# A change to a kernel

A Trainium2 kernel in raw Bass. Each change is traced through the code before it is run; then its result is given, and at the end why.

## The inputs

From the reference program:

~~~python
kernel_name = 'mk_gnn_ffn_d2_gnn_r8_9377a1'
~~~

The reference program's inputs, by name, type and shape:

~~~text
x: float32 [6250, 256]
src: int32 [100000]
dst: int32 [100000]
edge_weight: float32 [100000]
L0_gnn_w_nbr: float32 [256, 256]
L0_gnn_w_own: float32 [256, 256]
L0_gnn_bias: float32 [256]
L0_ffn_Wr: float32 [256, 8]
L0_ffn_br: float32 [8]
L0_ffn_ln_g: float32 [8, 256]
L0_ffn_ln_b: float32 [8, 256]
L0_ffn_W1: float32 [8, 256, 1024]
L0_ffn_b1: float32 [8, 1024]
L0_ffn_W2: float32 [8, 1024, 256]
L0_ffn_b2: float32 [8, 256]
L1_gnn_W: float32 [3, 256, 256]
L1_gnn_b: float32 [3, 256]
L1_gnn_gamma: float32 [3, 256]
L1_gnn_beta: float32 [3, 256]
L1_ffn_W_fx: float32 [256, 512]
L1_ffn_b_fx: float32 [512]
L1_ffn_W_x: float32 [256, 512]
L1_ffn_b_x: float32 [512]
L1_ffn_W_slice: float32 [64, 64]
L1_ffn_b_slice: float32 [64]
L1_ffn_W_q: float32 [64, 64]
L1_ffn_W_k: float32 [64, 64]
L1_ffn_W_v: float32 [64, 64]
L1_ffn_W_out: float32 [512, 256]
L1_ffn_b_out: float32 [256]
L1_ffn_temperature: float32 [1, 8, 1, 1]
~~~

## The kernel

This version passes the check below. Parts that the changes do not touch are left out, as marked.

~~~python
from contextlib import ExitStack
import concourse.bass as bass
from concourse import mybir
P = 128
F32 = mybir.dt.float32
I32 = mybir.dt.int32
U32 = mybir.dt.uint32
ALU = mybir.AluOpType
ACT = mybir.ActivationFunctionType
AX = mybir.AxisListType
EPS = 1e-5
N = 6250
D = 256
KD = D // P
NT = -(-N // P)
LAST = N - (NT - 1) * P
TG = 7
NG = NT // TG
# ... lines 19 to 28 left out
OH = 4
# ... lines 30 to 41 left out
LAYERS = 3
# ... lines 43 to 93 left out
def build(nc, ins, out, dram):
    with ExitStack() as top:
        def sb(name, shape, dt=F32, ctx=top):
            return ctx.enter_context(nc.sbuf_tensor(name, shape, dt))
        def pb(name, ctx, shape=(P, 512), dt=F32):
# ... lines 99 to 103 left out
        with ExitStack() as g:
            c.update(
# ... lines 106 to 109 left out
                dinv=sb("dinv", [P, NT], F32, g), late=sb("late", [P, 1], I32, g), apart=sb("apart", [P, 1], I32, g),
                unsorted=sb("unsorted", [P, 1], F32, g),
                mv=sb("mv", [P, NT, 2], F32, g), rs=sb("rs", [P, NT], F32, g),
            )
            c["ring"] = gather_ring(dram["table"], sem)
            c.update(s_clear=sem("a_clear"), s_x2=sem("a_x2"), s_hd=sem("a_hd"))
# ... lines 116 to 127 left out
        c["X"] = c["ACC"][:, :, 0:D]
        slices(nc, ins, out, c, sb, pb, sem)
def order_edges(nc, ins, dram, c, sb, pb, sem):
    full = P - 1
    rest = E - full * EF
    with ExitStack() as ctx:
# ... lines 134 to 164 left out
        with ExitStack() as pc, nc.Block() as block:
# ... lines 166 to 175 left out
            def _(v):
# ... lines 177 to 183 left out
                v.tensor_reduce(nfalls[:, :], falls[:, :], AX.X, ALU.add).then_inc(s_v, 1)
# ... lines 185 to 209 left out
def sort_edges(nc, ins, dram, t, rows, sem):
# ... lines 211 to 214 left out
    pos_i, number, cnt, tot, off, before, now, stage, pW, pC, dst_i, ones = (t[k] for k in (
        "pos_i", "number", "cnt", "tot", "off", "before", "now", "stage", "pW", "pC", "dst_i", "ones"))
# ... lines 217 to 219 left out
    with nc.Block() as block:
# ... lines 221 to 255 left out
        def _(v):
# ... lines 257 to 269 left out
            with v.Fori(0, BK) as b:
                v.tensor_scalar(mask[:, :], bkt[:, :], number[:, bass.ds(b, 1)], None, ALU.is_equal).then_inc(s_cnt, 1)
                v.wait_ge(s_cnt, b * 2 + 1)
                v.tensor_reduce(cnt[:, bass.ds(b, 1)], mask[:, :], AX.X, ALU.add).then_inc(s_cnt, 1)
# ... lines 274 to 318 left out
def prepare(nc, ins, dram, c, sb, pb, sem):
# ... lines 320 to 322 left out
    with ExitStack() as ctx:
# ... lines 324 to 348 left out
        stat = sb("stat_p", [P, NT, 6], F32, ctx)
        sd = sb("sd_p", [P, NT], F32, ctx)
# ... lines 351 to 379 left out
        def _(act):
# ... lines 381 to 383 left out
            act.dma_start(c["X"][:, 0:NT - 1, :], x[0:(NT - 1) * P, :].rearrange("(t p) d -> p t d", p=P)).then_inc(s_x, 16)
            act.dma_start(c["X"][0:LAST, NT - 1, :], x[(NT - 1) * P:N, :]).then_inc(s_x, 16)
            act.wait_ge(s_mv, NT)
            act.activation(sd[:, :], c["mv"][:, :, 1], ACT.Sqrt, bias=c["eps"][:, 0:1]).then_inc(s_sd, 1)
# ... lines 388 to 402 left out
        def _(v):
# ... lines 404 to 407 left out
            v.memset(c["X"][:, NT - 1, :], 0.0).then_inc(s_clear, 1)
            v.memset(c["eps"][:, :], EPS)
# ... lines 410 to 435 left out
            for t in range(NT):
                v.bn_stats(stat[:, t, :], c["X"][:, t, :]).then_inc(s_stat, 1)
            v.wait_ge(s_stat, NT)
            for t in range(NT):
                v.bn_aggr(c["mv"][:, t, :], stat[:, t, :]).then_inc(s_mv, 1)
            v.wait_ge(s_sd, 1)
            v.reciprocal(c["rs"][:, :], sd[:, :])
# ... lines 443 to 461 left out
            v.tensor_reduce(nlate[:, :], seen[:, :], AX.X, ALU.add).then_inc(s_out, 1)
# ... lines 463 to 481 left out
    r.update(rows=sb(f"rows_{name}", [P, R, AW], F32, ctx), now=sb(f"now_{name}", [P, R], I32, ctx),
             hot=sb(f"hot_{name}", [P, OH, P], F32, ctx))
# ... lines 484 to 519 left out
def steps_vector(nc, c, r, v, psum, width, layer, bodies=(0, NB), between=None):
    acc = c["ACC"][:, :, :].rearrange("p t d -> p (t d)")
# ... lines 522 to 549 left out
def steps_scale(nc, c, r, act, layer, bodies=(0, NB), between=None):
    with act.Fori(*bodies) as i:
        landed = [act.snap((layer * NB + i) * (16 * Q * U // R) + 16 * Q * (n + 1)) for n in range(U // R)]
        col = act.snap(i * U)
        for u in range(U):
# ... lines 555 to 557 left out
            act.activation(r["rows"][:, u % R, 0:D], r["rows"][:, u % R, 0:D], ACT.Copy,
                           scale=c["step_w"][:, bass.ds(col + u, 1)]).then_inc(r["s_scaled"], 1)
# ... lines 560 to 569 left out
def run_scale(c, r, act, layer, between):
    for s in range(STEPS):
# ... lines 572 to 574 left out
        act.activation(r["rows"][:, x, 0:D], r["rows"][:, x, 0:D], ACT.Copy,
                       scale=c["step_w"][:, s:s + 1]).then_inc(r["s_scaled"], 1)
# ... lines 577 to 593 left out
def run_vector(nc, c, r, v, psum, width, layer, between):
    acc = c["ACC"][:, :, :].rearrange("p t d -> p (t d)")
# ... lines 596 to 615 left out
def first_layer(nc, ins, dram, c, sb, pb, sem):
    with ExitStack() as ctx:
        w = sb("w_both", [P, KD, 2 * D], F32, ctx)
        bias = sb("bias_a", [P, D], F32, ctx)
        xn = sb("xn_a", [P, TG, D], F32, ctx)
        xt = sb("xt_a", [P, TG, D], F32, ctx)
# ... lines 622 to 633 left out
        with ExitStack() as pc, nc.Block() as block:
            turn_of = [u % 3 if u < TG - 1 else 1 for u in range(TG)]
            pT = [pb(f"pT_a{k}", pc) for k in range(2)]
# ... lines 637 to 639 left out
            def _(sp):
                sp.dma_start(w[:, :, 0:D], ins["L0_gnn_w_nbr"].rearrange("(k p) d -> p k d", p=P)).then_inc(s_w, 16)
                sp.dma_start(w[:, :, D:2 * D], ins["L0_gnn_w_own"].rearrange("(k p) d -> p k d", p=P)).then_inc(s_w, 16)
                sp.dma_start(bias[:, :], ins["L0_gnn_bias"].rearrange("(o d) -> o d", o=1).to_broadcast([P, D])).then_inc(s_w, 16)
# ... lines 644 to 653 left out
            def _(v):
                v.memset(zero[:, :], 0.0).then_inc(s_zero, 1)
                def normalised(t, slot):
                    v.tensor_scalar(xn[:, slot, :], c["X"][:, t, :], c["mv"][:, t, 0:1] if isinstance(t, int) else c["mv"][:, bass.ds(t, 1), 0],
                                    c["rs"][:, t:t + 1] if isinstance(t, int) else c["rs"][:, bass.ds(t, 1)],
                                    ALU.subtract, ALU.mult).then_inc(s_xn, 1)
                for u in range(TG):
                    normalised(u, u)
                v.wait_ge(s_w, 48)
                def group(g, ahead):
                    for u in range(TG):
                        t = g * TG + u
                        v.wait_ge(s_M, t + 2)
                        v.tensor_tensor(c["ACC"][:, t, 0:D], pO[turn_of[u]][:, 0:D], c["X"][:, t, :], ALU.add).then_inc(s_own, 1)
                        if ahead:
                            normalised(t + TG, u)
                        v.wait_ge(s_own, t + 1)
                        v.tensor_tensor(c["ACC"][:, t, 0:D], c["ACC"][:, t, 0:D], bias[:, :], ALU.add)
# ... lines 672 to 674 left out
                v.memset(c["ACC"][:, :, D:AW], 1.0)
            @block.scalar
            def _(act):
                with act.Fori(0, NG) as g:
                    for u in range(TG + 1):
                        if u < TG:
                            t = g * TG + u
                            act.wait_ge(s_T, t + 1)
                            act.activation(xt[:, u, :], pT[u % 2][:, 0:D], ACT.Copy).then_inc(s_xt, 1)
                        if u > 0:
# ... lines 685 to 687 left out
                            act.activation(h[:, t, :], pN[turn_of[u - 1]][:, 0:D], ACT.Copy).then_inc(s_h, 1)
            @block.tensor
            def _(pe):
                pe.wait_ge(s_w, 48)
                pe.matmul(pN[0][:, 0:P], c["ident"][:, :], c["ident"][:, :], start=True, stop=True).then_inc(s_M, 1)
                def turn(g, u):
                    pe.wait_ge(s_xn, g * TG + (u + 1))
                    wait(pe, s_xt, g * TG + (u - 1 if u else 0))
                    for k in range(KD):
                        mm = pe.transpose(pT[u % 2][:, k * P:(k + 1) * P], xn[:, u, k * P:(k + 1) * P], c["ident"][:, :])
                    mm.then_inc(s_T, 1)
                def group(g):
                    turn(g, 0)
                    for u in range(TG):
# ... lines 702 to 706 left out
                        for n, bank in enumerate((pN[turn_of[u]], pO[turn_of[u]])):
                            for k in range(KD):
                                mm = pe.matmul(bank[:, 0:D], xt[:, u, k * P:(k + 1) * P], w[:, k, n * D:(n + 1) * D],
# ... lines 710 to 723 left out
def first_steps(nc, ins, dram, c, moe, sb, pb, sem):
    with ExitStack() as ctx:
        ring_tiles(c["ring"], "r", sb, ctx)
        b = dict(
# ... lines 728 to 730 left out
            stat=sb("stat_r", [P, TG, 6], F32, ctx), mv=sb("mv_r", [P, TG, 2], F32, ctx),
            sd=sb("sd_r", [P, TG], F32, ctx), rs=sb("rs_r", [P, TG], F32, ctx),
# ... lines 733 to 735 left out
        q = {name: sem(f"r_{name}") for name in (
            "w", "deg", "rows", "stat", "mv", "sd", "rs", "u", "x", "T", "ut", "L", "lg", "top", "zero")}
# ... lines 738 to 744 left out
def token_rows(sp, dram, c, b, q, t, n):
    rows = dram["tokens"].rearrange("(t p) d -> p t d", p=P)
    sp.wait_ge(q["x"], t + n)
    sp.dma_start(rows[:, bass.ds(t, n), :], c["X"][:, bass.ds(t, n), :]).then_inc(q["rows"], 16)
# ... lines 749 to 775 left out
def steps_and_route(nc, ins, dram, c, moe, b, q):
    u1, ut, lg, stat, mv, sd, rs, t8, i8 = (b[k] for k in ("u1", "ut", "lg", "stat", "mv", "sd", "rs", "t8", "i8"))
    psum, pT, pL = b["bank"][0:OH], b["bank"][4:6], b["bank"][6:8]
    r = c["ring"]
    SUMS = STEPS + OH
    with nc.Block() as block:
# ... lines 782 to 798 left out
        def _(pe):
            def turns(i):
                t, n, _ = batch(i)
                for k in range(n):
# ... lines 803 to 805 left out
                    for a in range(KD):
                        mm = pe.transpose(pT[k % 2][:, a * P:(a + 1) * P], u1[:, k, a * P:(a + 1) * P], c["ident"][:, :])
                    mm.then_inc(q["T"], 1)
# ... lines 809 to 828 left out
        def _(act):
            def root(i, k):
                t, n, _ = batch(i)
                act.wait_ge(q["mv"], t * 2 + (k * n + n))
                act.activation(sd[:, 0:n], mv[:, 0:n, 1], ACT.Sqrt, bias=c["eps"][:, 0:1]).then_inc(q["sd"], 1)
            def turned(i):
                t, n, _ = batch(i)
                for k in range(n):
                    act.wait_ge(q["T"], t + (k + 1))
                    act.activation(ut[:, k, :], pT[k % 2][:, 0:D], ACT.Copy).then_inc(q["ut"], 1)
            def between(i, u):
                if u == 4:
                    root(i, 0)
                elif u == 14:
                    root(i, 1)
# ... lines 844 to 847 left out
            act.activation(b["dsd"][:, :], c["ACC"][:, :, D], ACT.Sqrt).then_inc(q["deg"], 1)
            root(None, 0)
            root(None, 1)
            turned(None)
        @block.vector
        def _(v):
            def source(t, k, half):
                return u1[:, k, :] if half else c["ACC"][:, t + k, 0:D]
            def stats(i, half):
# ... lines 857 to 860 left out
                for k in range(n):
                    v.bn_stats(stat[:, k, :], source(t, k, half)).then_inc(q["stat"], 1)
            def aggregates(i, half):
                t, n, _ = batch(i)
                v.wait_ge(q["stat"], t * 2 + (half * n + n))
                settle(v)
                for k in range(n):
                    v.bn_aggr(mv[:, k, :], stat[:, k, :]).then_inc(q["mv"], 1)
            def deviations(i, half):
                _, n, j = batch(i)
                v.wait_ge(q["sd"], j * 2 + (half + 1))
                v.reciprocal(rs[:, 0:n], sd[:, 0:n]).then_inc(q["rs"], 1)
            def normalised(i, half):
                t, n, j = batch(i)
                v.wait_ge(q["rs"], j * 2 + (half + 1))
                for k in range(n):
                    v.tensor_scalar(c["X"][:, t + k, :] if half else u1[:, k, :], source(t, k, half), mv[:, k, 0:1],
                                    rs[:, k:k + 1], ALU.subtract, ALU.mult).then_inc(q["x" if half else "u"], 1)
# ... lines 879 to 896 left out
            def kept(i):
                t, n, _ = batch(i)
                v.wait_ge(q["top"], t * 2 + 2 * n)
                settle(v)
                v.tensor_copy(moe["top"][:, bass.ds(t, n), :], t8[:, 0:n, 0:2])
                v.tensor_copy(moe["idx"][:, bass.ds(t, n), :], i8[:, 0:n, 0:2])
            def between(i, u):
# ... lines 904 to 909 left out
                elif u in (8, 18):
                    normalised(i, u // 18)
# ... lines 912 to 917 left out
                elif u == 30:
                    kept(i)
# ... lines 920 to 924 left out
            for half in range(2):
# ... lines 926 to 928 left out
                normalised(None, half)
# ... lines 930 to 932 left out
            kept(None)
            v.wait_ge(q["deg"], 1)
            v.reciprocal(c["dinv"][:, :], b["dsd"][:, :])
# ... lines 936 to 939 left out
def route_apart(nc, ins, dram, c, moe, b, q):
    u1, ut, wr, br, lg, stat, mv, sd, rs, t8, i8, dsd = (
        b[k] for k in ("u1", "ut", "wr", "br", "lg", "stat", "mv", "sd", "rs", "t8", "i8", "dsd"))
    pT, pL = b["bank"][0:3], b["bank"][3:6]
    with nc.Block() as block:
# ... lines 945 to 954 left out
        def _(v):
            v.memset(b["zero"][:, :, :], 0.0).then_inc(q["zero"], 1)
            v.wait_ge(q["deg"], 1)
            v.reciprocal(c["dinv"][:, :], dsd[:, :])
            v.wait_ge(q["w"], 16 * (2 + 3 * NE))
            def normalise(g, src, dst, r, done):
                for u in range(TG):
                    v.bn_stats(stat[:, u, :], src(u)).then_inc(q["stat"], 1)
                v.wait_ge(q["stat"], r * TG + TG)
                settle(v)
                for u in range(TG):
                    v.bn_aggr(mv[:, u, :], stat[:, u, :]).then_inc(q["mv"], 1)
                v.wait_ge(q["sd"], r + 1)
                v.reciprocal(rs[:, :], sd[:, :]).then_inc(q["rs"], 1)
                v.wait_ge(q["rs"], r + 1)
                for u in range(TG):
                    v.tensor_scalar(dst(u), src(u), mv[:, u, 0:1], rs[:, u:u + 1],
                                    ALU.subtract, ALU.mult).then_inc(done, 1)
            with v.Fori(0, NG) as g:
                normalise(g, lambda u: c["ACC"][:, g * TG + u, 0:D], lambda u: u1[:, u, :], g * 2, q["u"])
                v.wait_ge(q["u"], g * TG + TG)
                normalise(g, lambda u: u1[:, u, :], lambda u: c["X"][:, g * TG + u, :], g * 2 + 1, q["x"])
# ... lines 977 to 992 left out
        def _(act):
            act.activation(dsd[:, :], c["ACC"][:, :, D], ACT.Sqrt).then_inc(q["deg"], 1)
            with act.Fori(0, NG) as g:
                for k in range(2):
                    act.wait_ge(q["mv"], (g * 2 + k) * TG + TG)
                    act.activation(sd[:, :], mv[:, :, 1], ACT.Sqrt, bias=c["eps"][:, 0:1]).then_inc(q["sd"], 1)
                for u in range(TG):
                    act.wait_ge(q["T"], g * TG + u + 1)
                    act.activation(ut[:, u, :], pT[u % 3][:, 0:D], ACT.Copy).then_inc(q["ut"], 1)
        @block.tensor
        def _(pe):
            pe.wait_ge(q["w"], 16 * (2 + 3 * NE))
            def turn(g, u):
# ... lines 1006 to 1008 left out
                for k in range(KD):
                    mm = pe.transpose(pT[u % 3][:, k * P:(k + 1) * P], u1[:, u, k * P:(k + 1) * P], c["ident"][:, :])
                mm.then_inc(q["T"], 1)
# ... lines 1012 to 1023 left out
def place(nc, c, moe, sb, pb, sem):
    with ExitStack() as ctx:
# ... lines 1026 to 1028 left out
        before = sb("before", [P, P], F32, ctx)
# ... lines 1030 to 1072 left out
        def _(v):
# ... lines 1074 to 1092 left out
            then(v.reciprocal(moe["wt"][:, 0, :], den[:, :]))
# ... lines 1094 to 1121 left out
            for k in range(2):
                ins = v.tensor_reduce(posf[:, k, :], mk[:, k, :, :].rearrange("p e t -> p t e"), AX.X, ALU.add)
# ... lines 1124 to 1130 left out
def invert(nc, c, moe, sb, pb, sem):
    COLS = SLOTS // P
    M = 2 * TG
    with ExitStack() as ctx:
# ... lines 1135 to 1143 left out
        rows = sb("rows_i", [P, M, P], F32, ctx)
        cols = sb("cols_i", [P, M, COLS], F32, ctx)
# ... lines 1146 to 1155 left out
        def _(v):
# ... lines 1157 to 1164 left out
            def body(g):
                for n in range(M):
                    k, t = n % 2, g * TG + n // 2
                    wait(v, s_mm, g * M + (n + 1 - M))
# ... lines 1169 to 1174 left out
            v.wait_ge(s_mm, NG * M)
# ... lines 1176 to 1188 left out
        def _(pe):
            def body(g):
                for n in range(M):
                    pe.wait_ge(s_hot, g * M + (n + 1))
                    first = isinstance(g, int) and g == 0 and n == 0
                    last = isinstance(g, int) and g == NG - 1 and n == M - 1
# ... lines 1195 to 1200 left out
def experts(nc, ins, dram, c, moe, sb, pb, sem):
    with ExitStack() as ctx:
# ... lines 1203 to 1221 left out
        pT = pb("pT_e", ctx)
# ... lines 1223 to 1250 left out
        def _(v):
            def inputs(b, q):
# ... lines 1253 to 1257 left out
                for k in range(KD):
                    ins_ = v.tensor_scalar(xe[:, q, k, :], pT[:, k * BR:(k + 1) * BR], prm[:, q, k:k + 1],
# ... lines 1260 to 1278 left out
        def _(act):
# ... lines 1280 to 1282 left out
            def body(i):
                for q in range(2):
                    b = i * 2 + q
                    for j in range(HJ // 2):
                        act.wait_ge(s_mm1, b * (HJ // 2) + j + 1)
                        for n in range(2):
                            k = 2 * j + n
                            a = act.activation(h[:, k, :], pH[j][:, n * BR:(n + 1) * BR], ACT.Gelu,
                                               bias=prm[:, q, 2 * KD + k:2 * KD + k + 1])
# ... lines 1292 to 1294 left out
        def _(pe):
            def turn(b, q):
                pe.wait_ge(s_tok[q], 32)
                for m in range(2):
                    for k in range(KD):
                        mm = pe.transpose(pT[:, k * BR + m * P:k * BR + (m + 1) * P], tok[:, q, m, k * P:(k + 1) * P], c["ident"][:, :])
                mm.then_inc(s_T, 1)
            turn(0, 0)
            def body(i):
                for q in range(2):
# ... lines 1305 to 1315 left out
                    for m in range(2):
                        for k in range(KD):
                            mm = pe.transpose(pT[:, k * BR + m * P:k * BR + (m + 1) * P], tok[:, 1 - q, m, k * P:(k + 1) * P],
# ... lines 1319 to 1372 left out
def dense_doubts(v, c, d, s_ed, s_ix):
# ... lines 1374 to 1396 left out
    v.tensor_reduce(bad[:, 0:1], d["later_f"][:, :], AX.X, ALU.add)
    v.tensor_reduce(bad[:, 1:2], d["dst_f"][:, :], AX.X, ALU.add)
    v.tensor_reduce(bad[:, 3:4], d["seen"][:, :], AX.X, ALU.add).then_inc(s_ix, 1)
# ... lines 1400 to 1404 left out
    v.tensor_reduce(d["bads"][:, :], bad[:, :], AX.X, ALU.add).then_inc(s_ix, 1)
# ... lines 1406 to 1421 left out
def convolutions(nc, ins, dram, c, moe, sb, pb, sem):
    with ExitStack() as ctx:
        w = sb("w_g", [P, LAYERS, KD, D], F32, ctx)
        vec = sb("vec_g", [P, 3, LAYERS, D], F32, ctx)
        b = dict(
            w=w, vec=vec, stat=sb("stat_g", [P, TG, 6], F32, ctx),
            mv=sb("mv_g", [P, TG, 2], F32, ctx), sd=sb("sd_g", [P, TG], F32, ctx), rs=sb("rs_g", [P, TG], F32, ctx),
        )
        q = {name: sem(f"g_{name}") for name in (
            "w", "z", "stat", "mv", "sd", "rs", "zz", "z2", "z3", "xin", "T", "xt", "M", "h", "tab")}
        bank = [pb(f"bank_g{k}", ctx) for k in range(8)]
        b.update(pS=bank[0:OH], pT=bank[4:6], pM=bank[6:8])
        with ExitStack() as own:
            b.update(xin=sb("xin_g", [P, TG, D], F32, own), xt=sb("xt_g", [P, TG, D], F32, own))
            combine(nc, ins, dram, c, moe, b, q, sb, sem)
        d = dict(s_piece=[sem(f"h_piece{k}") for k in range(AB // 2)], s_used=sem("h_used"), s_sum=sem("h_sum"))
        apart = nc.values_load(c["apart"][0:1, 0:1], min_val=0, max_val=1,
                               skip_runtime_bounds_check_because="it is the minimum of 1 and a count")
        with nc.If(apart > 0):
            with ExitStack() as own:
                b.update(z=sb("z_p", [P, TG, D], F32, own), xin=sb("xin_p", [P, TG, D], F32, own),
                         xt=sb("xt_p", [P, TG, D], F32, own))
                ring_tiles(c["ring"], "p", sb, own)
                layers_apart(nc, dram, c, b, q)
        with nc.Else():
            with ExitStack() as own:
                b.update(z=sb("z_h", [P, 2, D], F32, own), xin=sb("xin_h", [P, 2, D], F32, own),
                         xt=sb("xt_h", [P, 2, D], F32, own))
                d.update(rows=sb("rows_h", [P, RG, D], F32, own), hot=sb("hot_h", [P, OH, P], F32, own),
                         piece=sb("piece_h", [P, AB, PC, P], F32, own), bank=bank)
                layers_hybrid(nc, dram, c, b, d, q)
def moments(v, b, q, n, src):
    for u in range(TG):
        v.bn_stats(b["stat"][:, u, :], src(u)).then_inc(q["stat"], 1)
    v.wait_ge(q["stat"], n * TG + TG)
    settle(v)
    for u in range(TG):
        v.bn_aggr(b["mv"][:, u, :], b["stat"][:, u, :]).then_inc(q["mv"], 1)
    v.wait_ge(q["sd"], n + 1)
    v.reciprocal(b["rs"][:, :], b["sd"][:, :]).then_inc(q["rs"], 1)
    v.wait_ge(q["rs"], n + 1)
def nodes_tensor(pe, c, b, q, l):
    w = b["w"]
    def turn(g, u):
        t = g * TG + u
        pe.wait_ge(q["xin"], l * NT + t + 1)
        if u >= 1:
            pe.wait_ge(q["xt"], l * NT + t)
        for k in range(KD):
            mm = pe.transpose(b["pT"][0][:, k * P:(k + 1) * P], b["xin"][:, u, k * P:(k + 1) * P], c["ident"][:, :])
        mm.then_inc(q["T"], 1)
    with pe.Fori(0, NG) as g:
        turn(g, 0)
        for u in range(TG):
            if u + 1 < TG:
                turn(g, u + 1)
            t = g * TG + u
            pe.wait_ge(q["xt"], l * NT + t + 1)
            if u >= 2:
                pe.wait_ge(q["h"], l * NT + t - 1)
            for k in range(KD):
                mm = pe.matmul(b["pM"][u % 2][:, 0:D], b["xt"][:, u, k * P:(k + 1) * P],
                               w[:, l, k, :] if isinstance(l, int) else w[:, bass.ds(l, 1), k, :].rearrange("p o d -> p (o d)"),
                               start=(k == 0), stop=(k == KD - 1))
            mm.then_inc(q["M"], 1)
def nodes_scalar(act, c, b, q, l):
    with act.Fori(0, NG) as g:
        act.wait_ge(q["mv"], l * NT + g * TG + TG)
        act.activation(b["sd"][:, :], b["mv"][:, :, 1], ACT.Sqrt, bias=c["eps"][:, 0:1]).then_inc(q["sd"], 1)
        if not isinstance(l, int):
            for u in range(TG):
                act.wait_ge(q["z3"], (l - 1) * NT + g * TG + u + 1)
                act.activation(b["xin"][:, u, :], b["z"][:, u, :], ACT.Relu).then_inc(q["xin"], 1)
        for u in range(TG + 1):
            if u < TG:
                act.wait_ge(q["T"], l * NT + g * TG + u + 1)
                act.activation(b["xt"][:, u, :], b["pT"][0][:, 0:D], ACT.Copy).then_inc(q["xt"], 1)
            if u > 0:
                t = g * TG + u - 1
                act.wait_ge(q["M"], l * NT + t + 2)
                settle(act)
                act.activation(c["ACC"][:, t, 0:D], b["pM"][(u - 1) % 2][:, 0:D], ACT.Copy,
                               scale=c["dinv"][:, bass.ds(t, 1)]).then_inc(q["h"], 1)
def nodes_sync(sp, dram, c, q, l):
    table = dram["table"].rearrange("(t p) d -> p t d", p=P)
    with sp.Fori(0, NG) as g:
# ... lines 1508 to 1515 stand in the diff
        block = ctx.enter_context(nc.Block())
        @block.sync
        def _(sp):
            tokens = dram["y"][0:2 * NT * P, :].rearrange("(k t p) d -> p k t d", k=2, p=P)
            def load(g):
                for k in range(2):
                    sp.dma_start(got[:, g % 2, k, :, :], tokens[:, k, g * TG:(g + 1) * TG, :]).then_inc(s_got[g % 2], 16)
            load(0)
            sp.dma_start(w[:, :, :, :], ins["L1_gnn_W"].rearrange("l (k p) d -> p l k d", p=P)).then_inc(q["w"], 16)
            for k, name in enumerate(("L1_gnn_b", "L1_gnn_gamma", "L1_gnn_beta")):
                sp.dma_start(vec[:, k, :, :], ins[name].rearrange("(o l) d -> o l d", o=1).to_broadcast([P, LAYERS, D])).then_inc(q["w"], 16)
            load(1)
            table = dram["table"].rearrange("(t p) d -> p t d", p=P)
            x2 = dram["x2"].rearrange("(t p) d -> p t d", p=P)
            for g in range(NG):
                if g + 2 < NG:
                    sp.wait_ge(s_sum, (g + 1) * 2 * TG)
# ... lines 1533 to 1545 stand in the diff
            pe.wait_ge(q["w"], 64)
            pe.matmul(b["pM"][0][:, 0:P], c["ident"][:, :], c["ident"][:, :], start=True, stop=True).then_inc(q["M"], 1)
# ... lines 1548 to 1557 stand in the diff
                        t = g * TG + u
                        if k:
                            v.wait_ge(s_sum, g * 2 * TG + u + 1)
# ... lines 1561 to 1572 stand in the diff
    result_kept(v, c, b, q, t, n)
def result_stats(v, c, b, q, t, n):
    v.wait_ge(q["zz"], t * 3 + n)
    settle(v)
    for k in range(n):
        v.bn_stats(b["stat"][:, k, :], c["ACC"][:, t + k, 0:D]).then_inc(q["zz"], 1)
def result_aggregates(v, b, q, t, n):
    v.wait_ge(q["zz"], t * 3 + 2 * n)
    settle(v)
    for k in range(n):
        v.bn_aggr(b["mv"][:, k, :], b["stat"][:, k, :]).then_inc(q["zz"], 1)
def result_kept(v, c, b, q, t, n):
    v.wait_ge(q["zz"], t * 3 + 3 * n)
    settle(v)
    v.tensor_copy(c["mvx"][:, bass.ds(t, n), :], b["mv"][:, 0:n, :])
def layers_apart(nc, dram, c, b, q):
    z, vec, mv, rs = b["z"], b["vec"], b["mv"], b["rs"]
    r = c["ring"]
    with nc.Block() as block:
        @block.sync
        def _(sp):
            sp.dma_start(c["X"][:, :, :], dram["x2"].rearrange("(t p) d -> p t d", p=P)).then_inc(c["s_x2"], 16)
            with sp.Fori(1, LAYERS) as l:
                nodes_sync(sp, dram, c, q, l)
            sp.wait_ge(q["tab"], 16 * NG * LAYERS)
        @block.gpsimd
        def _(g):
            with g.Fori(0, LAYERS) as l:
                g.wait_ge(q["tab"], l * (16 * NG) + 16 * NG)
                settle(g)
                steps_pool(nc, c, r, g, l + 1, dram["table"])
        @block.tensor
        def _(pe):
            with pe.Fori(1, LAYERS) as l:
                steps_tensor(nc, c, r, pe, b["pS"], D, l)
                nodes_tensor(pe, c, b, q, l)
            steps_tensor(nc, c, r, pe, b["pS"], D, LAYERS)
        @block.scalar
        def _(act):
            with act.Fori(1, LAYERS) as l:
                nodes_scalar(act, c, b, q, l)
            with act.Fori(0, NG) as g:
                act.wait_ge(q["mv"], LAYERS * NT + g * TG + TG)
                act.activation(b["sd"][:, :], mv[:, :, 1], ACT.Sqrt, bias=c["eps"][:, 0:1]).then_inc(q["sd"], 1)
        @block.vector
        def _(v):
            def row(k, l):
                return vec[:, k, bass.ds(l, 1), :].rearrange("p o d -> p (o d)")
            def epilogue(l, g):
                n = l * NG + g
                for u in range(TG):
                    t = g * TG + u
                    v.scalar_tensor_tensor(out=z[:, u, :], in0=c["ACC"][:, t, 0:D], scalar=c["dinv"][:, bass.ds(t, 1)],
                                           in1=row(0, l), op0=ALU.mult, op1=ALU.add).then_inc(q["z"], 1)
                v.wait_ge(q["z"], n * TG + TG)
                moments(v, b, q, n + NG, lambda u: z[:, u, :])
                for u in range(TG):
                    v.scalar_tensor_tensor(out=z[:, u, :], in0=z[:, u, :], scalar=mv[:, u, 0:1], in1=row(1, l),
                                           op0=ALU.subtract, op1=ALU.mult).then_inc(q["z2"], 1)
                for u in range(TG):
                    v.wait_ge(q["z2"], n * TG + u + 1)
                    v.scalar_tensor_tensor(out=z[:, u, :], in0=z[:, u, :], scalar=rs[:, u:u + 1], in1=row(2, l),
                                           op0=ALU.mult, op1=ALU.add).then_inc(q["z3"], 1)
            with v.Fori(1, LAYERS) as l:
                steps_vector(nc, c, r, v, b["pS"], D, l)
                v.wait_ge(r["s_add"], (l + 1) * STEPS + OH)
                settle(v)
                with v.Fori(0, NG) as g:
                    v.wait_ge(q["xin"], l * NT + g * TG)
                    epilogue(l - 1, g)
            steps_vector(nc, c, r, v, b["pS"], D, LAYERS)
            v.wait_ge(r["s_add"], (LAYERS + 1) * STEPS + OH)
            v.wait_ge(c["s_x2"], 16 * NG + 16)
            with v.Fori(0, NG) as g:
                epilogue(LAYERS - 1, g)
                v.wait_ge(q["z3"], (LAYERS - 1) * NT + g * TG + TG)
                for u in range(TG):
                    t = g * TG + u
                    v.scalar_tensor_tensor(out=c["ACC"][:, t, 0:D], in0=z[:, u, :], scalar=0.0, in1=c["X"][:, t, :],
                                           op0=ALU.max, op1=ALU.add).then_inc(q["zz"], 1)
                result_moments(v, c, b, q, g * TG, TG)
def layers_hybrid(nc, dram, c, b, d, q):
    z, vec, xin, xt, stat, mv, sd, rs = (b[k] for k in ("z", "vec", "xin", "xt", "stat", "mv", "sd", "rs"))
    bank = d["bank"]
    pS, pD = bank[0:OH], bank[6:8]
    pT, pM = ([bank[k][:, 0:D], bank[k][:, D:2 * D]] for k in (4, 5))
# ... lines 1659 to 1663 left out
    def dinv(t):
        return c["dinv"][:, t:t + 1]
    def used(l, s):
        return (l - 1) * PIECES + quota(s) // PC
    with nc.Block() as block:
        @block.sync
        def _(sp):
# ... lines 1671 to 1675 left out
            def store(l, k):
# ... lines 1677 to 1680 left out
                sp.dma_start(table[:, t:t + n, :], c["ACC"][:, t:t + n, 0:D]).then_inc(q["tab"], 16)
            def refill(l, a, e):
                table = tables[l].rearrange("(t p) d -> p t d", p=P)
                sp.wait_ge(q["tab"], TAB + 16 * (TILES * (l - 1) + 1 + max(group_of(t) for t in range(a, e))))
                sp.dma_start(c["X"][:, a:e, :], table[:, a:e, :]).then_inc(c["s_hd"], 16)
            def residual(k):
# ... lines 1687 to 1689 left out
                sp.wait_ge(c["s_x2"], 16 * (NG + k))
                sp.dma_start((xin, xt)[k % 2][:, 0:n, :], dram["x2"].rearrange("(t p) d -> p t d", p=P)[:, t:t + n, :]).then_inc(c["s_x2"], 16)
            loaded = 0
            for l in range(1, LAYERS + 1):
                for s in range(S0, STEPS):
# ... lines 1695 to 1697 left out
                    for k, (t, n, at) in enumerate(GROUPS):
                        if l < LAYERS and s == at + 21:
                            store(l, k)
                        if l == LAYERS and s == at - 12:
                            if k == 0:
                                sp.wait_ge(q["M"], LAYERS * NT + 1)
# ... lines 1704 to 1710 left out
                if l < LAYERS:
                    for k, (t, n, at) in enumerate(GROUPS):
                        if at + 21 >= STEPS:
                            store(l, k)
                            if k == TILES - 2:
                                sp.wait_ge(c["s_hd"], 16 * NG + 16 * (8 * (l - 1) + 6))
# ... lines 1717 to 1731 left out
        def _(pe):
            def turns(l, k):
                _, n, _ = GROUPS[k]
                for u in range(n):
                    o = l * NT + FIRST[k] + u
                    pe.wait_ge(q["xin"], o + 1)
                    pe.wait_ge(q["xt"], o - u)
                    for a in range(KD):
                        mm = pe.transpose(pT[u][:, a * P:(a + 1) * P], xin[:, u, a * P:(a + 1) * P], c["ident"][:, :])
                    mm.then_inc(q["T"], 1)
            def products(l, k):
                _, n, _ = GROUPS[k]
                for u in range(n):
                    o = l * NT + FIRST[k] + u
                    pe.wait_ge(q["xt"], o + 1)
                    pe.wait_ge(q["h"], o - u)
                    for a in range(KD):
                        mm = pe.matmul(pM[u], xt[:, u, a * P:(a + 1) * P], b["w"][:, l, a, :],
                                       start=(a == 0), stop=(a == KD - 1))
                    mm.then_inc(q["M"], 1)
            def dense(l, first, last):
                for m in range(first, last):
# ... lines 1754 to 1756 left out
                    if m == 0:
                        pe.wait_ge(c["s_hd"], 16 * NG + (16 * (8 * (l - 2) + 6) if l > 1 else 0))
                    if i == 0 and x == NT - PC and l > 1:
                        pe.wait_ge(c["s_hd"], 16 * NG + 16 * 8 * (l - 1))
                    if x == 0 and o >= 2:
                        pe.wait_ge(d["s_sum"], o - 1)
                    if m % PC == 0 and (n % 2 == 0 or m == 0):
                        pe.wait_ge(d["s_piece"][n % AB // 2], 32 * (n // AB) + (32 if n // 2 * 2 + 1 < LAYERS * PIECES else 16))
                    mm = pe.matmul(pD[o % 2][:, 0:D], d["piece"][:, n % AB, x % PC, :], c["X"][:, ORDER[x // PC] * PC + x % PC, :],
# ... lines 1766 to 1793 left out
        def _(act):
            for l in range(1, LAYERS + 1):
                for k, (t, n, _) in enumerate(GROUPS):
                    o = l * NT + FIRST[k]
                    act.wait_ge(q["mv"], o + n)
                    act.activation(sd[:, 0:n], mv[:, 0:n, 1], ACT.Sqrt, bias=c["eps"][:, 0:1]).then_inc(q["sd"], 1)
                    if l == LAYERS:
                        continue
                    for u in range(n):
                        act.wait_ge(q["z3"], o - NT + u + 1)
                        act.activation(xin[:, u, :], z[:, u, :], ACT.Relu).then_inc(q["xin"], 1)
                    act.wait_ge(q["T"], o + n)
                    for u in range(n):
                        act.activation(xt[:, u, :], pT[u], ACT.Copy).then_inc(q["xt"], 1)
                    act.wait_ge(q["M"], o + n + 1)
                    for u in range(n):
                        act.activation(c["ACC"][:, t + u, 0:D], pM[u], ACT.Copy, scale=dinv(t + u)).then_inc(q["h"], 1)
        @block.vector
        def _(v):
            acc = c["ACC"][:, :, :].rearrange("p t d -> p (t d)")
            def row(k, l):
                return vec[:, k, l - 1, :]
# ... lines 1816 to 1818 left out
            def dense_sum(l, i):
                o = (l - 1) * F + i
                v.wait_ge(d["s_used"], PT * (o + 1))
                v.tensor_tensor(c["ACC"][:, i, 0:D], pD[o % 2][:, 0:D], c["ACC"][:, i, 0:D], ALU.add).then_inc(d["s_sum"], 1)
            def sums(l, k):
                t, n, _ = GROUPS[k]
                if t < F:
                    v.wait_ge(d["s_sum"], (l - 1) * F + t + n)
                if l < LAYERS:
                    v.wait_ge(q["xin"], l * NT + FIRST[k])
                for u in range(n):
                    v.scalar_tensor_tensor(out=z[:, u, :], in0=c["ACC"][:, t + u, 0:D], scalar=dinv(t + u),
                                           in1=row(0, l), op0=ALU.mult, op1=ALU.add).then_inc(q["z"], 1)
            def stats(l, k):
                _, n, _ = GROUPS[k]
                v.wait_ge(q["z"], (l - 1) * NT + FIRST[k] + n)
                for u in range(n):
                    v.bn_stats(stat[:, u, :], z[:, u, :]).then_inc(q["stat"], 1)
            def aggregates(l, k):
                _, n, _ = GROUPS[k]
                v.wait_ge(q["stat"], l * NT + FIRST[k] + n)
                for u in range(n):
                    v.bn_aggr(mv[:, u, :], stat[:, u, :]).then_inc(q["mv"], 1)
            def deviations(l, k):
                _, n, _ = GROUPS[k]
                v.wait_ge(q["sd"], NG + (l - 1) * TILES + k + 1)
                v.reciprocal(rs[:, 0:n], sd[:, 0:n]).then_inc(q["rs"], 1)
            def gains(l, k):
                _, n, _ = GROUPS[k]
                for u in range(n):
                    v.scalar_tensor_tensor(out=z[:, u, :], in0=z[:, u, :], scalar=mv[:, u, 0:1], in1=row(1, l),
                                           op0=ALU.subtract, op1=ALU.mult).then_inc(q["z2"], 1)
            def shifts(l, k):
                _, n, _ = GROUPS[k]
                v.wait_ge(q["rs"], NG + (l - 1) * TILES + k + 1)
                v.wait_ge(q["z2"], (l - 1) * NT + FIRST[k] + n)
                for u in range(n):
                    v.scalar_tensor_tensor(out=z[:, u, :], in0=z[:, u, :], scalar=rs[:, u:u + 1], in1=row(2, l),
                                           op0=ALU.mult, op1=ALU.add).then_inc(q["z3"], 1)
            def results(l, k):
                t, n, _ = GROUPS[k]
                v.wait_ge(q["z3"], (l - 1) * NT + FIRST[k] + n)
                v.wait_ge(c["s_x2"], 16 * (NG + k + 1))
                for u in range(n):
                    v.scalar_tensor_tensor(out=c["ACC"][:, t + u, 0:D], in0=z[:, u, :], scalar=0.0, in1=(xin, xt)[k % 2][:, u, :],
                                           op0=ALU.max, op1=ALU.add).then_inc(q["zz"], 1)
            def result_stats(l, k):
                t, n, _ = GROUPS[k]
                v.wait_ge(q["zz"], FIRST[k] * 3 + n)
                for u in range(n):
                    v.bn_stats(stat[:, u, :], c["ACC"][:, t + u, 0:D]).then_inc(q["zz"], 1)
            def result_moments(l, k):
                t, n, _ = GROUPS[k]
                v.wait_ge(q["zz"], FIRST[k] * 3 + 2 * n)
                for u in range(n):
                    v.bn_aggr(c["mvx"][:, t + u, :], stat[:, u, :]).then_inc(q["zz"], 1)
# ... lines 1875 to 1930 left out
def fold_weights(nc, ins, c, wc, bc, diag, sb, pb, sem):
    with ExitStack() as ctx:
# ... lines 1933 to 1940 left out
        pT = [pb(f"pT_f{k}", ctx) for k in range(KD)]
# ... lines 1942 to 1958 left out
        def _(g):
            nc.gpsimd.affine_select(out=c["X"][:, NT - 1, :], in_=c["X"][:, NT - 1, :], compare_op=ALU.is_ge,
# ... lines 1961 to 1964 left out
        def _(v):
            v.memset(diag[:, :, :], 0.0).then_inc(s_zero, 1)
            v.wait_ge(s_mask, 2)
            v.reciprocal(c["rsx"][:, :], sdx[:, :])
# ... lines 1969 to 1974 left out
            v.reciprocal(rt[:, :], tp[:, :]).then_inc(s_v, 1)
            for k in range(KD):
                v.wait_ge(s_T, k + 1)
                v.tensor_copy(wxt[:, k, :, :].rearrange("p a n -> p (a n)"), pT[k][:, :]).then_inc(s_xt, 1)
# ... lines 1979 to 1991 left out
        def _(act):
            act.wait_ge(s_mask, 1)
            act.activation(sdx[:, :], c["mvx"][:, :, 1], ACT.Sqrt, bias=c["eps"][:, 0:1]).then_inc(s_mask, 1)
        @block.tensor
        def _(pe):
            pe.wait_ge(s_in, 16 * NIN)
            for k in range(KD):
                for a in range(PAIRS):
                    mm = pe.transpose(pT[k][:, a * P:(a + 1) * P], wx[:, k, a * P:(a + 1) * P], c["ident"][:, :])
# ... lines 2001 to 2010 left out
def slice_nodes(nc, c, wc, bc, SWT, sums, sb, pb, sem):
# ... lines 2012 to 2015 left out
    with ExitStack() as ctx:
# ... lines 2017 to 2025 left out
        s_sum, s_inv, s_sw, s_W, s_swt, s_S, s_zero, s_end = (sem("s_sum"), sem("s_inv"), sem("s_sw"), sem("s_W"),
                                                              sem("s_swt"), sem("s_S"), sem("s_zero"), sem("s_end"))
        pT = pb("pT_s", ctx)
# ... lines 2029 to 2044 left out
        def _(v):
            v.memset(zero[:, :], 0.0).then_inc(s_zero, 1)
            v.memset(z[:, :, :], 0.0).then_inc(s_z, 1)
            def normalised(t, x):
                wait(v, s_S, t + (2 - UN) if not isinstance(t, int) or t >= UN else 0)
                v.tensor_copy(un[:, x, D:AW], c["valid"][:, bass.ds(t, 1)])
                v.tensor_scalar(un[:, x, 0:D], c["X"][:, t, :], c["mvx"][:, bass.ds(t, 1), 0], c["rsx"][:, bass.ds(t, 1)],
                                ALU.subtract, ALU.mult).then_inc(s_un, 1)
            def logits(t, x):
# ... lines 2054 to 2056 left out
                v.tensor_reduce(red[:, x, 0, :], heads(z[:, x, :]), AX.X, ALU.max).then_inc(s_max, 1)
# ... lines 2058 to 2061 left out
            def weights(t, x):
                v.wait_ge(s_exp, t + 1)
                v.tensor_reduce(red[:, x, 1, :], heads(z[:, x, :]), AX.X, ALU.add).then_inc(s_sum, 1)
                v.wait_ge(s_sum, t + 1)
                v.reciprocal(red[:, x, 2, :], red[:, x, 1, :]).then_inc(s_inv, 1)
# ... lines 2067 to 2071 left out
            for t in range(LEAD):
                normalised(t, t)
            logits(0, 0)
            def step(s, x, live):
                if live(1):
                    logits(s + 1, (x + 1) % RS)
                if live(LEAD):
                    normalised(s + LEAD, (x + LEAD) % UN)
# ... lines 2080 to 2085 left out
        def _(act):
            def step(s, x, live):
                if live(0):
                    act.wait_ge(s_T, s + 1)
                    act.activation(ut[:, x % 2, :], pT[:, 0:D], ACT.Copy).then_inc(s_ut, 1)
# ... lines 2091 to 2093 left out
                if live(-4):
                    act.wait_ge(s_W, s - 3)
                    settle(act)
                    act.activation(SWT[:, s - 4, :], pW[:, :], ACT.Copy).then_inc(s_swt, 1)
            run(act, step, 4)
        @block.tensor
        def _(pe):
# ... lines 2101 to 2104 left out
            def step(s, x, live):
                if live(0):
                    pe.wait_ge(s_un, s + 1)
                    wait(pe, s_ut, s)
                    for n in range(KD):
                        mm = pe.transpose(pT[:, n * P:(n + 1) * P], un[:, x, n * P:(n + 1) * P], c["ident"][:, :])
# ... lines 2111 to 2133 left out
def attend(nc, ins, c, diag, sums, mo, sb, pb, sem):
    with ExitStack() as ctx:
# ... lines 2136 to 2194 left out
        def _(v):
# ... lines 2196 to 2208 left out
            then(v.reciprocal(inv[:, 1, :], inv[:, 0, :]))
# ... lines 2210 to 2232 left out
            then(v.tensor_reduce(red[:, 0, :], sc[:, :, :], AX.X, ALU.max))
# ... lines 2234 to 2237 left out
            then(v.tensor_reduce(red[:, 1, :], sc[:, :, :], AX.X, ALU.add))
            then(v.reciprocal(red[:, 2, :], red[:, 1, :]))
# ... lines 2240 to 2250 left out
def project(nc, ins, out, c, SWT, mo, sb, pb, sem):
    with ExitStack() as ctx:
# ... lines 2253 to 2258 left out
        def _(sp):
            sp.dma_start(bo[:, :], ins["L1_ffn_b_out"].rearrange("(o d) -> o d", o=1).to_broadcast([P, D])).then_inc(s_in, 16)
            rows = out[0:(NT - 1) * P, :].rearrange("(t p) d -> p t d", p=P)
            with sp.Fori(0, NG - 1) as g:
                sp.wait_ge(s_x, g * TG + TG)
                sp.dma_start(rows[:, bass.ds(g * TG, TG), :], c["X"][:, bass.ds(g * TG, TG), :]).then_inc(s_out, 16)
            sp.wait_ge(s_x, NT)
            sp.dma_start(rows[:, (NG - 1) * TG:NT - 1, :], c["X"][:, (NG - 1) * TG:NT - 1, :]).then_inc(s_out, 16)
            sp.dma_start(out[(NT - 1) * P:N, :], c["X"][0:LAST, NT - 1, :]).then_inc(s_out, 16)
            sp.wait_ge(s_out, 16 * (NG + 1))
        @block.scalar
        def _(act):
            def body(g):
                for u in range(TG):
# ... lines 2273 to 2275 left out
                    act.activation(wt[:, u, :], SWT[:, g * TG + u, :], ACT.Copy).then_inc(s_wt, 1)
# ... lines 2277 to 2293 left out
        def _(v):
            v.wait_ge(s_in, 16)
            with v.Fori(0, NG) as g:
                for u in range(TG):
                    t = g * TG + u
                    v.tensor_tensor(c["X"][:, t, :], c["X"][:, t, :], bo[:, :], ALU.add).then_inc(s_b, 1)
                for u in range(TG):
# ... lines 2301 to 2303 left out
                    v.tensor_tensor(c["X"][:, t, :], pO[u][:, 0:D], c["X"][:, t, :], ALU.add).then_inc(s_x, 1)
# ... lines 2305 to 2328 left out
~~~

## The check

Each version is built for the chip and then run in the instruction-level simulator with its race detector on. The run must end, and the outputs must be finite and agree with the reference within bounds. A version can fail by a data race, a semaphore race, a deadlock, NaN or inf, wrong values, a read of memory that it has not written, or a refusal by the build. The simulator fills memory that was never written with NaN and refuses most reads of bytes that still belong to an earlier tile.

## Change 1, to the kernel above

~~~diff
--- before.py
+++ after.py
@@ -1508,8 +1508,9 @@
         sp.wait_ge(q["h"], l * NT + g * TG + TG)
         sp.dma_start(table[:, bass.ds(g * TG, TG), :], c["ACC"][:, bass.ds(g * TG, TG), 0:D]).then_inc(q["tab"], 16)
 def combine(nc, ins, dram, c, moe, b, q, sb, sem):
-    w, vec, xin, mv, rs = b["w"], b["vec"], b["xin"], b["mv"], b["rs"]
+    w, vec, xin = b["w"], b["vec"], b["xin"]
     with ExitStack() as ctx:
+        mv, sd, rs = sb("mv_c", [P, 2, TG, 2], F32, ctx), sb("sd_c", [P, 2, TG], F32, ctx), sb("rs_c", [P, 2, TG], F32, ctx)
         got = sb("got_c", [P, 2, 2, TG, D], F32, ctx)
         s_sum = sem("c_sum")
         s_got = [sem(f"c_got{h}") for h in range(2)]
@@ -1533,13 +1534,12 @@
                     load(g + 2)
                 tiles = slice(g * TG, (g + 1) * TG)
                 sp.wait_ge(s_sum, (g + 1) * 2 * TG)
+                if g > 0:
+                    sp.wait_ge(c["s_x2"], 16 * g)
                 sp.dma_start(x2[:, tiles, :], c["X"][:, tiles, :]).then_inc(c["s_x2"], 16)
                 sp.wait_ge(q["h"], g * TG + TG)
                 sp.dma_start(table[:, tiles, :], c["ACC"][:, tiles, 0:D]).then_inc(q["tab"], 16)
-                sp.wait_ge(c["s_x2"], 16 * (g + 1))
-                sp.dma_start(c["X"][:, tiles, :], c["ACC"][:, tiles, 0:D]).then_inc(c["s_hd"], 16)
             sp.wait_ge(q["tab"], 16 * NG)
-            sp.wait_ge(c["s_hd"], 16 * NG)
             sp.wait_ge(q["w"], 64)
         @block.tensor
         def _(pe):
@@ -1548,10 +1548,34 @@
             nodes_tensor(pe, c, b, q, 0)
         @block.scalar
         def _(act):
-            nodes_scalar(act, c, b, q, 0)
+            def root(g):
+                act.wait_ge(q["mv"], g * TG + TG)
+                act.activation(sd[:, g % 2, :], mv[:, g % 2, :, 1], ACT.Sqrt, bias=c["eps"][:, 0:1]).then_inc(q["sd"], 1)
+            def kept(g):
+                act.wait_ge(c["s_x2"], 16 * (g + 1))
+                act.wait_ge(q["h"], g * TG + TG)
+                for t in range(g * TG, (g + 1) * TG):
+                    i = act.activation(c["X"][:, t, :], c["ACC"][:, t, 0:D], ACT.Copy)
+                i.then_inc(c["s_hd"], 16)
+            root(0)
+            for g in range(NG):
+                if g + 1 < NG:
+                    root(g + 1)
+                for u in range(TG + 1):
+                    t = g * TG + u
+                    if u < TG:
+                        act.wait_ge(q["T"], t + 1)
+                        act.activation(b["xt"][:, u, :], b["pT"][0][:, 0:D], ACT.Copy).then_inc(q["xt"], 1)
+                    if u > 0:
+                        act.wait_ge(q["M"], t + 1)
+                        act.activation(c["ACC"][:, t - 1, 0:D], b["pM"][(u - 1) % 2][:, 0:D], ACT.Copy,
+                                       scale=c["dinv"][:, t - 1:t]).then_inc(q["h"], 1)
+                if g > 0:
+                    kept(g - 1)
+            kept(NG - 1)
         @block.vector
         def _(v):
-            for g in range(NG):
+            def added(g):
                 v.wait_ge(s_got[g % 2], 32 * (g // 2 + 1))
                 for k in range(2):
                     for u in range(TG):
@@ -1561,12 +1585,25 @@
                         v.scalar_tensor_tensor(out=c["X"][:, t, :], in0=got[:, g % 2, k, u, :], scalar=moe["wt"][:, k, t:t + 1],
                                                in1=c["X"][:, t, :] if k else c["ACC"][:, t, 0:D],
                                                op0=ALU.mult, op1=ALU.add).then_inc(s_sum, 1)
-                v.wait_ge(s_sum, g * (2 * TG) + 2 * TG)
-                moments(v, b, q, g, lambda u: c["X"][:, g * TG + u, :])
+                v.wait_ge(s_sum, (g + 1) * 2 * TG)
                 for u in range(TG):
-                    v.wait_ge(q["M"], g * TG + 1)
-                    v.tensor_scalar(xin[:, u, :], c["X"][:, g * TG + u, :], mv[:, u, 0:1], rs[:, u:u + 1],
+                    v.bn_stats(b["stat"][:, u, :], c["X"][:, g * TG + u, :]).then_inc(q["stat"], 1)
+                v.wait_ge(q["stat"], g * TG + TG)
+                for u in range(TG):
+                    v.bn_aggr(mv[:, g % 2, u, :], b["stat"][:, u, :]).then_inc(q["mv"], 1)
+            def normalised(g):
+                v.wait_ge(q["sd"], g + 1)
+                v.reciprocal(rs[:, g % 2, :], sd[:, g % 2, :]).then_inc(q["rs"], 1)
+                v.wait_ge(q["rs"], g + 1)
+                v.wait_ge(q["M"], g * TG + 1)
+                for u in range(TG):
+                    v.tensor_scalar(xin[:, u, :], c["X"][:, g * TG + u, :], mv[:, g % 2, u, 0:1], rs[:, g % 2, u:u + 1],
                                     ALU.subtract, ALU.mult).then_inc(q["xin"], 1)
+            added(0)
+            for g in range(NG):
+                if g + 1 < NG:
+                    added(g + 1)
+                normalised(g)
 def result_moments(v, c, b, q, t, n):
     result_stats(v, c, b, q, t, n)
     result_aggregates(v, b, q, t, n)
~~~

### Trace

1. The diff in order.
 - Header: `mv, sd, rs` become new two-slot tiles `mv_c` [P,2,7,2], `sd_c` and `rs_c` [P,2,7]; growth is 112+56+56 = 224 bytes a partition.
 - Sync: a wait `s_x2 >= 16*g` before each x2 store. The DMA that copied ACC into X, with its `s_hd` increments, goes, as do sync's waits on `s_x2` and `s_hd`.
 - Scalar: `nodes_scalar` is replaced by static `root`, xt and ACC copies, and `kept`, which copies ACC into X and adds 16 to `s_hd` once per group.
 - Vector: the loop is split into `added(g)` and `normalised(g)`, skewed by one group. The `settle` calls that came through `moments` and `nodes_scalar` go.

2. Constants: N = 6250 gives NT = 49, TG = 7, NG = 7. Vector order is added0, added1, norm0, added2, norm1, …, added6, norm5, norm6. Scalar order is root0, root1, nodes0, root2, nodes1, kept0, root3, nodes2, kept1, …, root6, nodes5, kept4, nodes6, kept5, kept6.

3. Does the skew deadlock?
 - `added(2)` needs load(2), which sync issues in trip 0 after `s_sum` 14, before its wait on `h` 7. That is met by added0 alone.
 - `added(4)` needs load(4), sync trip 2, reached after `h` 14, so after nodes1. Nodes1 needs norm1, which vector issues before added3. Scalar reaches nodes1 after root2, which needs `mv` 21 from added2, before norm1.
 - `added(6)` needs sync trip 4, after `h` 28, so nodes3. That follows root4 (`mv` 35, added4) and norm3, both ahead of added6.
 - kept0 waits for `s_x2` 16, the store of trip 0. kept5 waits for 96, the store of trip 5, which needs `h` 35 to be reached; nodes4 is earlier on Scalar. No cycle remains.

4. Semaphore counts for the node pipeline. The old wait was `q["M"] >= t + 2` with t the previous tile, g*7+u+1. The new one is `t + 1` with t = g*7+u, the same number. PE's leading identity matmul gives M = 1, so u = 1 of group 0 waits for 2. Last tile: g = 6, u = 7, t = 49, waits for 50 = 1+49. `scale=c["dinv"][:, t - 1:t]` and ACC index t-1 match. Totals stay at mv 49, sd 7, stat 49, rs 7, xin 49 and h 49, so the later offsets such as `NG + (l - 1) * TILES` hold.

5. `xin` is single-buffered. norm(g) waits for `q["M"] >= g*7+1`, which is the initial matmul plus all products of group g-1. Group g-1's transposes precede its last matmul on PE, and the Trainium skill's TensorE page says matmuls complete in program order. Closed. `xt` and pT: group g+1's first xt copy follows Scalar's wait for M of the last tile of group g, after all reads of xt. PE's write of pM[0] for u = 0 waits for that xt copy, which follows the last ACC copy on Scalar's FIFO. Closed.

6. Slot reuse. bn_aggr in added(g+1) overwrites slot (g-1)%2 of `mv`. Its readers are root(g-1), which finished before norm(g-1) passed `q["sd"] >= g`, and norm(g-1)'s own tensor_scalars, which added(g+1)'s waits on its own later `s_sum` increments cover. root(g+1) overwrites `sd` of g-1: it waits for mv of added(g+1), issued after Vector waited `q["rs"] >= g`, so that reciprocal is done. Every slot is written before it is read: mv by bn_aggr, sd by root, rs by the reciprocal.

7. `stat` has one slot, and added1 comes right after added0: bn_stats of group 1 overwrites what bn_aggr of group 0 reads, with no wait on `mv` between. Is that a same-engine race? It is write after read, not the read-after-write that the Trainium skill's VectorE page calls unsafe. Group 1's `s_sum` waits, on increments issued on Vector after bn_aggr of group 0, cover that read before bn_stats of group 1. Read-after-write on stat is guarded by `v.wait_ge(q["stat"], g * TG + TG)`, and on rs by `q["rs"] >= g + 1`. The mean in mv is covered by sd, since root itself waited for mv. Closed.

8. The dropped `settle`. Its body is left out. The static hybrid code runs `aggregates` after a `stat` wait and the ACC copy after an `M` wait without it, and the new loops are static too. The waits above carry the dependencies themselves.

9. `kept(g)` writes X of group g. X was read by the x2 store, covered by `act.wait_ge(c["s_x2"], 16 * (g + 1))`. It was read by bn_stats and norm(g): norm → xin → transpose → T → xt → matmul → M → h orders those, and `q["h"] >= g*7+7` closes it and also the read of ACC written on the same engine. The table DMA reads ACC at the same time, a harmless second read. added(g+1) touches other X tiles.

10. `s_x2` counts. Store g+1 is issued only after sync sees 16*(g+1), so two stores never share a partial count: kept(g)'s 16*(g+1) means stores 0..g, every engine of each. Last: 112. Sync no longer waits for 112, but Scalar does in kept6.

11. `i.then_inc(c["s_hd"], 16)` sits on the last of seven copies. ScalarE is strict FIFO, so the last completion stands for the seven. Total is 7*16 = 112, as before. Is 16 on a compute instruction legal? The Trainium skill overview says compute semaphores go by 1 and DMA semaphores by 16, and its DMA page says to dedicate one that is 0 at first DMA use. Here `s_hd` reaches 112 from Scalar before refill DMAs add to it. The counts remain multiples of 16, and sync previously also started hybrid at 112. Whether a builder objects cannot be read from the code; this remains a residual risk, not a shown fault.

12. Removed final waits. After the block, hybrid's PE waits for `s_hd >= 16*NG` before X is read. Vector rewrites ACC 42..48 in layer 1, which kept6 reads: the block end separates them. `first_layer` ends its Vector program with `v.memset(c["ACC"][:, :, D:AW], 1.0)` without any increment, and ACC is used by the next block, so the block end orders unfinished engine work. The x2 store is covered by Scalar's wait for 112 before that end, and `tab` by sync's wait. The apart branch rests on the same boundary. Freed tiles `xin_g` and `xt_g` have had their readers finish through `h`.

13. Operands. `mv[:, g % 2, :, 1]` and `sd[:, g % 2, :]` are both [P,7]; `mv[:, g % 2, u, 0:1]` and `rs[:, g % 2, u:u + 1]` are [P,1] of fp32. The Copy is fp32 in SBUF, so values match the old DMA. `b["mv"]`, `b["sd"]` and `b["rs"]` are written in the layers before they are read there.

14. Weighed: no fault is shown. The riskiest new access is Scalar's write of X in `kept`, closed by its `s_x2` and `q["h"]` waits; the 16-step compute increment and the block end after kept6 carry the remaining doubt. The forecast is a pass.

Verdict before the run: it passes the check (chance of passing: 80 in 100).

### Result

The version passed the check.

## Why change 1 passed

A near version failed with a semaphore race:

~~~text
SemaphoreRace: SP (I-22109) increments semaphore 114:a_x2 from 16 to 32 and is not ordered after Activation (I-22264)'s wait for it >= 16, which can be met by SP (I-22102) (incremented it to 16) and also by this update: on hardware the wait may pass after either.
~~~

From that version to this one (the hunks that bear on the fault; 4 others are left out):

~~~diff
--- before.py
+++ after.py
@@ -1534,9 +1535,9 @@
                 tiles = slice(g * TG, (g + 1) * TG)
                 sp.wait_ge(s_sum, (g + 1) * 2 * TG)
+                if g > 0:
+                    sp.wait_ge(c["s_x2"], 16 * g)
                 sp.dma_start(x2[:, tiles, :], c["X"][:, tiles, :]).then_inc(c["s_x2"], 16)
                 sp.wait_ge(q["h"], g * TG + TG)
                 sp.dma_start(table[:, tiles, :], c["ACC"][:, tiles, 0:D]).then_inc(q["tab"], 16)
-                if g > 0:
-                    sp.wait_ge(c["s_x2"], 16 * (g + 1))
             sp.wait_ge(q["tab"], 16 * NG)
             sp.wait_ge(q["w"], 64)
~~~

The place most easily broken is the `s_x2` count. Scalar now waits on it in `act.wait_ge(c["s_x2"], 16 * (g + 1))` while sync issues the next store. The line that keeps it right is `sp.wait_ge(c["s_x2"], 16 * g)` under `if g > 0:`, before the store. Store 1 goes out only after 16 has arrived, so 16 means all of store 0.

The near version waited after the table DMA for `16 * (g + 1)`, and only when `g > 0`. Trip 0 therefore waited for nothing on `s_x2`. Store 1 could be in flight with store 0, exactly the named update "from 16 to 32" by I-22109 against the Activation wait for 16, I-22264. Its trip 1 waited for 32 before store 2, so that gap was the only one.

The deciding rule lies behind the message: an increment that a wait did not count must be ordered after that wait or after the increments that it counted. The Trainium skill's DMA page gives the hardware reason: each engine of a DMA adds its own 1, so two DMAs in flight on one semaphore can fill a count early.

Before change 1, `sp.wait_ge(c["s_x2"], 16 * (g + 1))` ran on every trip and protected this. The skewed pipeline holds through step 3's cycle check and the two-slot tiles.

The trace in hindsight. The forecast was right, and step 10 decided it: "two stores never share a partial count".

False: step 1, "before each x2 store"; trip 0 has no wait, so six of seven stores have one.

Step 8 argues by analogy with the hybrid code, because the body of `settle` is left out. Step 12 takes block-end ordering from `first_layer`, whose memset stands beside left-out lines.

The pass settles, for builder and simulator only, step 11's doubt over a 16-step increment from an activation, step 7's reuse of `stat` and step 12's block end. It does not settle the DMA page's rule that a semaphore be 0 at first DMA use: in the hybrid branch `s_hd` stands at 112 when the first refill adds to it. On a chip this is not run.

To carry over. When a wait on a DMA semaphore moves to another engine, check that each next transfer on that semaphore which the wait does not count is still issued only after the full count of the ones that it counts has arrived or after that wait has passed, the first trip included.
